# A change to a kernel

A Trainium2 kernel in raw Bass. Each change is traced through the code before it is run; then its result is given, and at the end why.

## The inputs

From the reference program:

~~~python
kernel_name = 'mk_gnn_ffn_d2_gnn_r16_4bb171'
~~~

The reference program's inputs, by name, type and shape:

~~~text
x: float32 [6250, 256]
src: int32 [100000]
dst: int32 [100000]
edge_attr_4: float32 [100000, 4]
edge_weight: float32 [100000]
L0_gnn_W1: float32 [256, 512]
L0_gnn_b1: float32 [512]
L0_gnn_W2: float32 [512, 256]
L0_gnn_b2: float32 [256]
L0_ffn_router_w: float32 [8, 256]
L0_ffn_w1: float32 [8, 256, 256]
L0_ffn_b1: float32 [8, 256]
L0_ffn_w2: float32 [8, 256, 256]
L0_ffn_b2: float32 [8, 256]
L1_gnn_mlp_w: float32 [5, 512, 256]
L1_gnn_mlp_b: float32 [5, 256]
L1_gnn_ew1: float32 [5, 1, 128]
L1_gnn_ew2: float32 [5, 3, 128]
L1_gnn_bn_g: float32 [5, 256]
L1_gnn_bn_b: float32 [5, 256]
L1_ffn_W_gat: float32 [256, 16]
L1_ffn_att_src: float32 [4, 4]
L1_ffn_att_dst: float32 [4, 4]
L1_ffn_b_gat: float32 [16]
L1_ffn_ln_gamma: float32 [16]
L1_ffn_ln_beta: float32 [16]
L1_ffn_W1: float32 [4, 256, 512]
L1_ffn_b1: float32 [4, 512]
L1_ffn_W2: float32 [4, 512, 256]
L1_ffn_b2: float32 [4, 256]
L1_ffn_edge_index: int32 [2, 65536]
~~~

## The kernel

This version passes the check below. Parts that the changes do not touch are left out, as marked.

~~~python
from contextlib import ExitStack
import concourse.bass as bass
from concourse import mybir
F32 = mybir.dt.float32
I32 = mybir.dt.int32
BF16 = mybir.dt.bfloat16
F16 = mybir.dt.float16
ALU = mybir.AluOpType
ACT = mybir.ActivationFunctionType
AX = mybir.AxisListType
ds = bass.ds
P = 128
N, D = 6250, 256
NT = -(-N // P)
NP = NT * P
FB = D // P
# ... lines 17 to 32 left out
LAYERS = 5
HEADS, XD = 4, 4
HX = HEADS * XD
# ... lines 36 to 39 left out
START = 1
TW = D + 4
AW = HEADS + HX
TRI = 3 * HEADS
GAW = AW + TRI // 2
# ... lines 45 to 52 left out
RA, RC, RD = 3, 6, 2
HW_N = 16
HCODES = HW_N * P
# ... lines 56 to 59 left out
NQ = LQ + HQ
# ... lines 61 to 75 left out
class Chain:
    def __init__(self, eng, sem, base=0):
        self.eng, self.sem, self.n = eng, sem, base
    def __call__(self, ins, wait=True):
# ... lines 80 to 83 left out
def hold(eng):
    eng.nop(nofuse=True)
class Shared:
    pass
class Space:
    def __init__(self, nc, ctx, sems, name):
        self.nc, self.ctx, self.sems, self.name = nc, ctx, sems, name
    def sb(self, name, shape, dt=F32):
        return self.ctx.enter_context(self.nc.sbuf_tensor(f"{self.name}_{name}", shape, dt))[:]
    def ps(self, name, shape):
        return self.ctx.enter_context(self.nc.psum_tensor(f"{self.name}_{name}", shape, F32))[:]
    def sem(self, name, dma=False, pool_dma=False):
        handle = self.nc.alloc_semaphore(f"{self.name}_{name}")
        if not pool_dma:
            self.sems.append(handle)
        if not (dma or pool_dma):
            self.nc.sync.sem_inc(handle, START)
        return handle
class Sort:
    def __init__(self, sp, sh, T, nchunks, key, rec, row, cw, one, cuts=(), keys=NT, win=None):
        parts, self.one, self.keys = P, one, keys
        self.sh, self.parts, self.T, self.nchunks = sh, parts, T, nchunks
# ... lines 106 to 111 left out
        self.by = self.win
# ... lines 113 to 116 left out
        self.after = sp.sb("after", [keys, nchunks])
# ... lines 118 to 123 left out
        self.link, self.summed, self.turned = sp.sem("link"), sp.sem("summed"), sp.sem("turned")
        self.after_done, self.winsum, self.rows_done = sp.sem("after_done"), sp.sem("winsum"), sp.sem("rows_done")
        self.part_done = sp.sem("part_done")
    def dve(self, nc, dve):
        sh, parts = self.sh, self.parts
        link = Chain(dve, self.link)
# ... lines 130 to 136 left out
        before, keys = link.n, self.keys
# ... lines 138 to 144 left out
        nc.vector.sem_inc(self.counted, 1)
        dve.wait_ge(self.summed, START + 1)
        link = Chain(dve, self.link, before + keys)
# ... lines 148 to 151 left out
        nc.vector.sem_inc(self.ends_done, 1)
# ... lines 153 to 164 left out
        sh = self.sh
# ... lines 166 to 174 left out
    def _place(self, nc, dve, link, t0, t1, more):
        sh, parts, n_t, before = self.sh, self.parts, t1 - t0, link.n
# ... lines 177 to 203 left out
        link = Chain(dve, self.link, before + keys * per)
# ... lines 205 to 213 left out
        nc.vector.sem_inc(self.part_done, 1)
        return link
    def pe(self, nc, pe):
        sh, parts = self.sh, self.parts
# ... lines 218 to 222 left out
        sh = self.sh
# ... lines 224 to 231 left out
class PackedSort(Sort):
    def __init__(self, sp, sh, T, key, rec, row, one, rows, srcs, win):
# ... lines 234 to 236 left out
        self.by, self.srcs = sp.sb("by", [P, T]), srcs
# ... lines 238 to 245 left out
        self.begun = self.after[:, 0:NQ // U]
# ... lines 247 to 249 left out
        self.total, self.before = sp.sb("total", [P, 1]), self.sums[:, 3 * P:3 * P + 1]
        self.at, self.over = sp.sb("at", [P, HW_N]), sp.sb("over", [P, HW_N])
        self.totalled, self.ranked = sp.sem("totalled"), sp.sem("ranked")
    def _mark(self, nc, dve, link):
        sh, row = self.sh, slice(PAIR_ROW, PAIR_ROW + 1)
# ... lines 255 to 279 left out
        nc.vector.sem_inc(self.totalled, 1)
# ... lines 281 to 289 left out
    def _tables(self, nc, dve, link):
        sh, keys, row = self.sh, self.keys, slice(PAIR_ROW, PAIR_ROW + 1)
# ... lines 292 to 311 left out
        nc.vector.sem_inc(self.marked, 1)
# ... lines 313 to 317 left out
        nc.vector.sem_inc(self.after_done, 1)
# ... lines 319 to 324 left out
        nc.vector.sem_inc(self.rows_done, 1)
# ... lines 326 to 328 left out
        nc.vector.sem_inc(self.rows_done, 1)
# ... lines 330 to 340 left out
        nc.tensor.matmul(self.before, self.sh.below, self.total, start=True, stop=True).then_inc(self.ranked, 1)
        super().pe(nc, pe)
    def _tables_pe(self, nc, pe):
        sh, keys = self.sh, self.keys
# ... lines 345 to 349 left out
        for n, by in enumerate((sh.ones[0:keys, :], self.split)):
# ... lines 351 to 357 left out
        nc.tensor.matmul(self.wide[:, 0:NQ // U], self.split, self.begun, start=True, stop=True).then_inc(self.winsum, 1)
class Scatter:
    def __init__(self, sp, T, row, rec, table, last_lanes=P):
        self.T, self.row, self.rec, self.table, self.last_lanes = T, row, rec, table, last_lanes
        self.written = [sp.sem(f"written{h}", pool_dma=True) for h in range(RINGS)]
# ... lines 363 to 387 left out
class Gather:
    def __init__(self, sp, nchunks, nodes, table, width, place=True):
        self.table, self.width = table, width
        self.turns = nchunks // SU
        self.nodes = nodes
        self.rows = [sp.sb(f"rows{s}", [P, U, width]) for s in range(S)] if place else None
        self.here = [sp.sem(f"here{s}", pool_dma=True) for s in range(S)]
        self.used = sp.sem("used")
# ... lines 396 to 405 left out
class Aggregate:
    def __init__(self, sp, sh, g, edges, cw, agg, agge=None, place=True, by=None):
        self.by = by
        self.sh, self.g, self.edges, self.cw, self.agg, self.agge = sh, g, edges, cw, agg, agge
        self.hot = [sp.sb(f"hot{s}", [P, U, P]) for s in range(S)] if place else None
        self.turns = g.turns
        self.hot_ready = sp.sem("hot_ready")
        self.bank = [sp.ps(f"bank{u}", [P, 512]) for u in range(U)]
        self.added = [sp.sem(f"added{u}") for u in range(U)]
        if agge is not None:
            self.edge_added = sp.sem("edge_added")
# ... lines 417 to 441 left out
    def _sums(self, nc, dve, it, i, s, edge_terms):
        for u, w in enumerate(windows_of(nc, mybir.EngineType.DVE, self.cw, i * SU + s * U, U)):
            dve.wait_ge(self.g.used, START + it * SU + (s * U + u + 1 + AHEAD))
            dve.wait_ge(self.added[(u - 1) % U], START + it * S + s + (u > 0))
            to = self.agg[:, :, ds(w * P, P)]
            prod = self.bank[u][:, 0:D].rearrange("p (f n) -> p f n", f=FB)
            nc.vector.tensor_tensor(to, to, prod, ALU.add).then_inc(self.added[u], 1)
# ... lines 449 to 473 left out
class PairAggregate(Aggregate):
    HALVES = 2
    def __init__(self, sp, sh, g, sort_tables, agg, agge, place, weight, listed, by, flat):
        rows = sort_tables[PAIR_ROW:PAIR_ROW + 1, :].bitcast(I32)
        super().__init__(sp, sh, g, None, rows[:, 0:NPR], agg, agge, place=False, by=by)
        self.flat, self.listed = flat, listed
        self.slots, self.land = rows[:, PAIR_SLOT:PAIR_SLOT + NPR], rows[:, PAIR_LAND:PAIR_LAND + NPR // U]
        self.free = rows[:, PAIR_FREE:PAIR_FREE + NQ // U]
        self.place, self.weight = place, weight
        self.near = [sp.sb(f"near{h}", [P, U, TW]) for h in range(self.HALVES)]
        self.attr = [sp.sb(f"attr{h}", [P, U, 4]) for h in range(self.HALVES)]
        self.raw = sp.sb("raw", [P, SU, RC])
        self.raw_here = [sp.sem(f"raw_here{s}", dma=True) for s in range(S)]
        self.landed, self.copied, self.attr_made = sp.sem("landed"), sp.sem("copied"), sp.sem("attr_made")
# ... lines 488 to 490 left out
    def dve(self, nc, dve, l, edge_terms, after_set):
        turns = self.turns_in(l)
        self._matrices(nc, dve, l, 0, 0, edge_terms)
        for i in range(turns):
            for s in range(S):
                if s + 1 < S:
                    self._matrices(nc, dve, l, i, s + 1, edge_terms)
                elif i + 1 < turns:
                    self._matrices(nc, dve, l, i + 1, 0, edge_terms)
                self._sums(nc, dve, pairs_before(l) // SU + i, i, s, edge_terms)
                after_set(i, s)
# ... lines 502 to 519 left out
        it = pairs_before(l) // SU + i
# ... lines 521 to 553 left out
    def sp(self, nc, sp, l, edge_terms):
        turns, turn0 = chunks_in(l) // SU, chunks_before(l) // SU
        def relay(i, s):
# ... lines 557 to 561 left out
            nc.sync.sem_inc(self.landed, 1)
# ... lines 563 to 583 left out
class Blocks:
    RING, LEAD = 3, 32
    def __init__(self, sp, sh, rows, take, table):
        tables = rows[PAIR_ROW:PAIR_ROW + 1, :].bitcast(I32)
        self.sh, self.table = sh, table
        self.windows, self.end = tables[:, LP:NPR], tables[:, PAIR_END:PAIR_END + NT]
        self.source, self.cell = take(P, HP), take(P, HP)
        self.codes = take(P, HCODES // 2).bitcast(F16)
        self.src_hot = [take(P, P // 2).bitcast(BF16) for _ in range(self.RING)]
        self.cell_hot = [take(P, HCODES // 2).bitcast(BF16) for _ in range(self.RING)]
        self.kept = [take(P, HCODES // 2).bitcast(F16) for _ in range(2)]
        self.zero = take(P, 1)
        self.bank = sp.ps("bank", [P, 2 * HCODES])
        self.clear, self.hots, self.paired = sp.sem("clear"), sp.sem("hots"), sp.sem("paired")
        self.taken, self.ready, self.zeroed = sp.sem("taken"), sp.sem("ready"), sp.sem("zeroed")
        self.stored = [sp.sem(f"stored{j}", dma=True) for j in range(2)]
# ... lines 600 to 605 left out
    def dve(self, nc, dve):
        nc.vector.memset(self.zero, 0.0).then_inc(self.zeroed, 1)
        for j in range(2):
            nc.vector.memset(self.half(j), 0.0).then_inc(self.clear, 1)
        for n in range(HW_N):
            ins = nc.vector.tensor_scalar(self.codes[:, n * P:(n + 1) * P], self.sh.iota, float(n * P), None, ALU.add)
        ins.then_inc(self.ready, 1)
        dve.wait_ge(self.ready, START + 1)
        for n in range(HP):
            j = n % self.RING
            if n >= self.RING:
                dve.wait_ge(self.paired, START + n - self.RING + 1)
                hold(dve)
            nc.vector.tensor_scalar(self.src_hot[j], self.codes[:, 0:P], self.source[:, n:n + 1], None, ALU.is_equal)
            nc.vector.tensor_scalar(self.cell_hot[j], self.codes, self.cell[:, n:n + 1], None,
                                    ALU.is_equal).then_inc(self.hots, 1)
# ... lines 622 to 633 left out
    def act(self, nc, act):
        act.wait_ge(self.zeroed, START + 1)
# ... lines 636 to 650 left out
    def sp(self, nc, sp):
        for w in range(NT):
            sp.wait_ge(self.taken, START + w + 1)
            hold(sp)
            sp.dma_start(self.table[w], self.kept[w % 2]).then_inc(self.stored[w % 2], 16)
        for j in range(2):
            sp.wait_ge(self.stored[j], len(range(j, NT, 2)) * 16)
class Dense:
# ... lines 659 to 664 left out
    def __init__(self, sp, sh, rows, table, blocks, banks):
        tables = rows[PAIR_ROW:PAIR_ROW + 1, :].bitcast(I32)
        self.sh, self.table, self.blocks, self.bank = sh, table, blocks, banks
        self.at = tables[:, PAIR_HEAVY:PAIR_HEAVY + HW_N]
        flat = sh.h.rearrange("p f n -> p (f n)")
        words, slot = HW_N * 3 * D // 2, self.SPAN * HCODES // 2
        self.thirds = flat[:, 0:words].bitcast(BF16).rearrange("p (k q d) -> p k q d", k=HW_N, q=3)
        self.slot = [flat[:, words + j * slot:words + (j + 1) * slot].bitcast(F16).rearrange(
            "p (w c) -> p w c", w=self.SPAN) for j in range(2)]
        at = words + 2 * slot - HW_N * D
        self.fresh = flat[:, at:at + HW_N * D].rearrange("p (k d) -> p k d", k=HW_N)
        self.fresh_here = sp.sem("dense_fresh_here", dma=True)
        self.here = [sp.sem(f"dense_here{j}", dma=True) for j in range(2)]
        self.cut, self.split = sp.sem("dense_cut"), sp.sem("dense_split")
        self.summed = sp.sem("dense_summed")
        self.scaled, self.joined = sp.sem("dense_scaled"), sp.sem("dense_joined")
# ... lines 681 to 687 left out
    def load_table(self, nc, act, l):
        for k0 in range(0, HW_N, 4):
            windows = numbers_of(nc, mybir.EngineType.Activation, self.at, k0, 4, NT - 1)
            for k, w in enumerate(windows):
                act.dma_start(self.fresh[:, k0 + k, :],
                              self.table[ds(w * P, P), 0:D]).then_inc(self.fresh_here, 16)
    def load_blocks(self, nc, act, l, g):
        n = self.width(g)
        act.dma_start(self.slot[g % 2][:, 0:n, :],
                      self.blocks[g * self.SPAN:g * self.SPAN + n].rearrange("w p c -> p w c")).then_inc(self.here[g % 2], 16)
# ... lines 698 to 732 left out
    def dve(self, nc, dve, l, i, s, settled):
# ... lines 734 to 747 left out
        for u in units:
# ... lines 749 to 754 left out
            to = self.sh.agg[:, f, at:at + n]
            nc.vector.tensor_tensor(to, to, bank, ALU.add).then_inc(self.joined, 1)
# ... lines 757 to 759 left out
class Grow:
    HB1, HB2, PRES, SLOTS1, SLOTS2, HIDS = 4, 2, 3, 3, 4, 4
    LEAD, COST1, COST2 = 64, 5.0, 1.76
    def __init__(self, sp, sh, spare, room, x0, both, x2, first, router, mixture):
        self.sh, self.tok, self.x0, self.both, self.x2 = sh, sh.agg, x0, both, x2
# ... lines 765 to 767 left out
        weights = sp.sb("weights", [P, FB * self.HB1 * P + self.HB1 * D])
# ... lines 769 to 785 left out
        self.first_here, self.head_here = sp.sem("first_here", dma=True), sp.sem("head_here", dma=True)
        self.x_here = [sp.sem(f"x_here{j}", dma=True) for j in range(2)]
        self.biases_here = sp.sem("biases_here", dma=True)
        self.expert_here = [sp.sem(f"expert_here{e}", dma=True) for e in range(XB)]
        self.both_stored = [sp.sem(f"both_stored{j}", dma=True) for j in range(2)]
        self.base_here = [sp.sem(f"base_here{j}", dma=True) for j in range(3)]
        self.x2_stored = [sp.sem(f"x2_stored{j}", dma=True) for j in range(3)]
# ... lines 793 to 800 left out
        self.link = sp.sem("link")
# ... lines 802 to 804 left out
    def sp(self, nc, sp):
        w1, b1, w2, b2 = self.first
        sp.dma_start(self.v1, w1.rearrange("(f p) h -> p f h", p=P)).then_inc(self.first_here, 16)
        sp.dma_start(self.c1, b1.rearrange("(b p) -> p b", p=P),
                     allow_slow_non_contiguous=True).then_inc(self.first_here, 16)
# ... lines 810 to 813 left out
        for f in range(FB):
            sp.dma_start(self.head[:, f, :], self.router[:, f * P:(f + 1) * P].rearrange("e p -> p e"),
                         allow_slow_non_contiguous=True).then_inc(self.head_here, 16)
        w1, b1, w2, b2 = self.mixture
        sp.dma_start(self.b1, b1.rearrange("e (b p) -> p (e b)", p=P),
                     allow_slow_non_contiguous=True).then_inc(self.biases_here, 16)
# ... lines 820 to 848 left out
        sh = self.sh
# ... lines 850 to 1111 left out
class LastFfn:
    def __init__(self, sp, sh, tok, HB, w1, b1, w2, b2, share, base, out, parts, take):
        self.tok, self.HB, self.d, self.share, self.base, self.out = tok, HB, (w1, b1, w2, b2), share, base, out
        self.parts = parts
        tiles = [take(P, GT, D) for _ in range(7)] + [sp.sb("tile", [P, GT, D])]
        self.acc, self.old = tiles[0:2], [tiles[2 + 2 * n:4 + 2 * n] for n in range(len(parts))]
        self.w1, self.w2 = sp.sb("w1", [P, FB, HB * P]), sp.sb("w2", [P, HB, D])
        self.b1, self.b2 = sp.sb("b1", [P, HB]), sp.sb("b2", [P, D])
        self.hid = [sp.sb(f"hid{j}", [P, HB, GW]) for j in range(2)]
        self.pre = [sp.ps(f"pre{j}", [P, 2, 512]) for j in range(2)]
        self.y = [sp.ps(f"y{j}", [P, 512]) for j in range(4)]
        self.loaded = sp.sem("loaded", dma=True)
        self.here, self.stored = ([sp.sem(f"{n}{j}", dma=True) for j in range(2)] for n in ("here", "stored"))
        self.pre_done, self.act_done, self.y_done = sp.sem("pre_done"), sp.sem("act_done"), sp.sem("y_done")
        self.y_used, self.part_added, self.link = sp.sem("y_used"), sp.sem("part_added"), sp.sem("link")
    def sp_load(self, nc, sp):
        w1, b1, w2, b2 = self.d
        sp.dma_start(self.w1, w1.rearrange("(f p) h -> p f h", p=P)).then_inc(self.loaded, 16)
        sp.dma_start(self.b1, b1.rearrange("(b p) -> p b", p=P), allow_slow_non_contiguous=True).then_inc(self.loaded, 16)
        sp.dma_start(self.w2, w2.rearrange("(b p) d -> p b d", p=P)).then_inc(self.loaded, 16)
        sp.dma_start(self.b2, b2.partition_broadcast(P)).then_inc(self.loaded, 16)
    def sp(self, nc, sp):
        rows = self.out.shape[0] - (NG - 1) * GW
        whole, rest = rows // P, rows % P
        def load(g):
# ... lines 1137 to 1140 left out
            for old, (table, _) in zip(self.old, self.parts):
                sp.dma_start(old[j], group_rows(table, g)).then_inc(self.here[j], 16)
# ... lines 1143 to 1158 left out
    def pe(self, nc, pe):
        HB = self.HB
# ... lines 1161 to 1181 left out
        pe.wait_ge(self.loaded, 4 * 16)
# ... lines 1183 to 1187 left out
    def act(self, nc, act):
        act.wait_ge(self.loaded, 4 * 16)
# ... lines 1190 to 1198 left out
    def dve(self, nc, dve):
        terms = len(self.parts) + 1
        dve.wait_ge(self.loaded, 4 * 16)
# ... lines 1202 to 1220 left out
class Norm:
    def __init__(self, sp, sh, src, normed=None, both=None, tok=None, head=None, head_out=None, add=None,
                 summed=None, depth=2):
        self.sh, self.src, self.normed, self.both, self.tok = sh, src, normed, both, tok
# ... lines 1225 to 1231 left out
        self.here = [sp.sem(f"here{j}", dma=True) for j in range(depth)]
        self.link, self.stored = sp.sem("link"), sp.sem("stored")
# ... lines 1234 to 1254 left out
    def sp(self, nc, sp):
        def load(g, j):
            sp.dma_start(self.x[j % self.depth], group_rows(self.src, g)).then_inc(self.here[j % self.depth], 16)
# ... lines 1258 to 1287 left out
    def dve(self, nc, dve):
        def group(g, j, i, last):
# ... lines 1290 to 1320 left out
            else:
                nc.vector.sem_inc(self.out_done, 1)
# ... lines 1323 to 1379 left out
class Degree:
    COLS = 16
    STEPS = -(-E1T // COLS)
    def __init__(self, sp, sh, win, rec, out):
        self.sh, self.win, self.rec, self.place, self.out = sh, win, rec, rec[:, :, 1], out
        bf = mybir.dt.bfloat16
        self.in_win = [sp.sb(f"in_win{j}", [P, self.COLS, NT], bf) for j in range(2)]
        self.in_place = [sp.sb(f"in_place{j}", [P, self.COLS, P], bf) for j in range(2)]
        self.away_win, self.away = sp.sb("away_win", [P, self.COLS, NT], bf), sp.sb("away", [P, self.COLS, P], bf)
        self.low, self.dinv = sp.sb("low", [NT, P]), sp.sb("dinv", [NT, P])
        bank = sp.ps("bank", [P, 512])
        self.deg, self.col = bank[0:NT, 0:P], bank[:, P:P + NT]
        self.squared, self.made, self.counted = sp.sem("squared"), sp.sem("made"), sp.sem("counted")
        self.floored, self.some_done, self.root_done = sp.sem("floored"), sp.sem("some_done"), sp.sem("root_done")
        self.inverted = sp.sem("inverted")
        self.dinv_done, self.turned = sp.sem("dinv_done"), sp.sem("turned")
        self.stored = sp.sem("stored", dma=True)
# ... lines 1397 to 1399 left out
        sh = self.sh
# ... lines 1401 to 1421 left out
    def act_step(self, nc, act, i):
# ... lines 1423 to 1431 left out
        for to, away in ((self.in_win[j], self.away_win), (self.in_place[j], self.away)):
            ins = nc.scalar.activation(to[:, 0:n, :], away[:, 0:n, :], ACT.Relu, bias=self.sh.ones[:, 0:1], scale=-1.0)
# ... lines 1434 to 1438 left out
        nc.scalar.activation(self.dinv, self.dinv, ACT.Sqrt).then_inc(self.root_done, 1)
    def sp(self, nc, sp):
# ... lines 1441 to 1454 stand in the diff
        self.a = PairAggregate(sp, sh, self.g, *pairs, by=sh.dinv_row, flat=place)
        self.g.rows = [place[:, s * U * TW:(s + 1) * U * TW].rearrange("p (u w) -> p u w", u=U) for s in range(S)]
# ... lines 1457 to 1465 stand in the diff
        self.tab = [tabled[:, k, 0:D] for k in range(2)] + [bank[:, 0:D] for bank in self.a.bank]
        self.ntab = len(self.tab)
        self.edge_banks = [self.own[:, o, 0:HW] for o in range(FB)] + [bank[:, 0:HW] for bank in self.a.bank]
# ... lines 1469 to 1476 stand in the diff
        self.ew_made, self.ew_kept = sp.sem("ew_made"), sp.sem("ew_kept")
        self.own_done, self.own_added = sp.sem("own_done"), sp.sem("own_added")
        self.dense = Dense(sp, sh, rows, table, blocks, [self.own[:, o, :] for o in range(FB)] +
# ... lines 1480 to 1482 left out
        return l * self.TILES
    def own_at(self, l, i, s):
# ... lines 1485 to 1504 stand in the diff
                sp.wait_ge(self.row_done, START + l * NT + t1)
                hold(sp)
                at = t0 % self.RING
                sp.dma_start(self.table[t0 * P:t1 * P, 0:words].rearrange("(t p) d -> p t d", p=P),
                             self.rows[:, at:at + t1 - t0, 0:words]).then_inc(self.stored[n], 16)
            self.a.sp(nc, sp, l, l == 0)
# ... lines 1511 to 1522 stand in the diff
                    ins = nc.scalar.activation(sh.agg[:, f, m * HW:(m + 1) * HW], self.zero.to_broadcast([P, HW]),
                                               ACT.Identity, bias=self.b[:, l * FB + f:l * FB + f + 1])
# ... lines 1525 to 1533 left out
        for l in range(LAYERS):
# ... lines 1535 to 1545 left out
            self.a.act(nc, act, l, l == 0, self.zero, before_set)
# ... lines 1547 to 1558 left out
    def pool(self, nc, pool):
        nc.gpsimd.memset(self.agge, 0.0).then_inc(self.edge_clear, 1)
        at = GROW_D + SPREAD_D + BUILD_D
        self.scat.pool(nc, pool, at, at + FIRST_D)
        at = at + FIRST_D
        for l in range(LAYERS):
# ... lines 1565 to 1568 left out
            if l + 1 < LAYERS:
                self.scat.pool(nc, pool, at, at + PER_D[l])
                at = at + PER_D[l]
    def pe(self, nc, pe):
        sh = self.sh
        nc.tensor.sem_inc(self.g.used, AHEAD)
        nc.tensor.sem_inc(self.a.edge_added, U)
        def nodes(l):
            w = self.w
            pe.wait_ge(self.w_here, (l + 1) * 16)
# ... lines 1579 to 1588 left out
            for f in range(FB):
                ins = nc.tensor.matmul(self.ewp, self.ewt[:, l, f, :], w[:, FB + f, :], start=(f == 0),
                                       stop=(f == FB - 1))
            ins.then_inc(self.ew_made, 1)
        def own(l, m):
            pe.wait_ge(self.own_added, START + self.own_base(l) + m)
            hold(pe)
            for o in range(FB):
# ... lines 1597 to 1600 left out
                if l:
                    ins = nc.tensor.matmul(self.own[:, o, 0:HW], self.ewm[:, o * P:(o + 1) * P],
                                           self.agge[:, ds(m * HW, HW)], start=False, stop=True)
            ins.then_inc(self.own_done, 1)
        def edge(m):
            for o in range(FB):
                n = m * FB + o
                if n >= len(self.edge_banks):
# ... lines 1609 to 1615 stand in the diff
                pe.wait_ge(self.ew_kept, START + l + 1)
            for i in range(self.a.turns_in(l)):
                for s in range(S):
# ... lines 1619 to 1629 left out
                    pe.wait_ge(self.a.added[b], START + NPR // U)
                for m in range(self.TILES):
                    edge(m)
# ... lines 1633 to 1641 stand in the diff
            for t0, t1, n in self.STORES:
                if l or t0 >= self.RING:
                    dve.wait_ge(self.stored[t0 // GT % 2], START + (l * self.STORED[t0 // GT % 2] +
# ... lines 1645 to 1656 left out
            nc.vector.tensor_copy(self.ewm, self.ewp).then_inc(self.ew_kept, 1)
# ... lines 1658 to 1684 left out
        for l in range(LAYERS):
# ... lines 1686 to 1708 left out
            link(nc.vector.tensor_tensor(sh.scale, self.bn_g[:, l * FB:(l + 1) * FB], self.rstd, ALU.mult))
            link(nc.vector.tensor_tensor(self.part, self.mv[:, :, 0], sh.scale, ALU.mult))
            nc.vector.tensor_tensor(sh.shift, self.bn_b[:, l * FB:(l + 1) * FB], self.part,
# ... lines 1712 to 1720 left out
class Shares:
    def __init__(self, sp, v, E, all_first, share, tiles=None):
        self.v, self.E, self.all_first, self.share = v, E, all_first, share
        if tiles is None:
            tiles = [sp.sb(n, [P, NT, E]) for n in ("rank", "cmp", "ex")] + [sp.sb(n, [P, NT]) for n in ("most", "total")]
        self.rank, self.cmp, self.ex, self.most, self.total = tiles
        self.low_done, self.ex_done = sp.sem("gate_low"), sp.sem("gate_ex")
    def dve(self, nc, dve, link):
        E = self.E
        wide = lambda x: x.rearrange("p (t o) -> p t o", o=1).to_broadcast([P, NT, E])
        link(nc.vector.tensor_reduce(self.most, self.v, AX.X, ALU.max))
        nc.vector.tensor_tensor(self.ex, self.v, wide(self.most), ALU.subtract).then_inc(self.low_done, 1)
        dve.wait_ge(self.ex_done, START + 1)
        if self.all_first:
            link(nc.vector.tensor_reduce(self.total, self.ex, AX.X, ALU.add))
            link(nc.vector.reciprocal(self.total, self.total))
            link(nc.vector.tensor_tensor(self.ex, self.ex, wide(self.total), ALU.mult))
        top2(nc, link, self.ex if self.all_first else self.v, self.rank, self.cmp, E)
        link(nc.vector.scalar_tensor_tensor(self.share, self.rank, 1.5, self.ex, ALU.is_lt, ALU.mult))
        link(nc.vector.tensor_reduce(self.total, self.share, AX.X, ALU.add))
        link(nc.vector.tensor_scalar(self.total, self.total, 1e-12, None, ALU.max))
        link(nc.vector.reciprocal(self.total, self.total))
        link(nc.vector.tensor_tensor(self.share, self.share, wide(self.total), ALU.mult))
# ... lines 1744 to 1746 left out
class Tail:
    EARLY, ALL = 2, 3
    HB = 4
# ... lines 1750 to 1758 left out
    def __init__(self, sp, sh, h16, table, edges, cw, share, d, weights, ys, room):
        self.sh, self.h16, self.table, self.edges, self.cw, self.d = sh, h16, table, edges, cw, d
        self.share, self.ys = share, ys
        self.w1, self.w2, self.b1, self.b2 = weights
        self.pairs = NC2 // (2 * V)
# ... lines 1764 to 1802 left out
        self.loaded, self.stored = sp.sem("loaded", dma=True), sp.sem("stored", dma=True)
# ... lines 1804 to 1823 left out
    def sp(self, nc, sp):
        for n, src in enumerate(self.d):
            sp.dma_start(self.att[:, n, :], src.partition_broadcast(P)).then_inc(self.loaded, 16)
        sp.wait_ge(self.rows_ready, START + 1)
        hold(sp)
        sp.dma_start(self.table.rearrange("(t p) w -> p t w", p=P), self.row).then_inc(self.stored, 16)
        for g in range(0, NG):
            for e in range(self.EARLY):
                sp.wait_ge(self.y_kept, START + (self.unit(g, e) + 1) * GT)
                hold(sp)
                sp.dma_start(group_rows(self.ys[e], g), self.keep).then_inc(self.y_stored, 16)
        for g in range(0, NG):
            sp.wait_ge(self.y_kept, START + (self.unit(g, self.EARLY) + 1) * GT)
            hold(sp)
            sp.dma_start(group_rows(self.ys[self.EARLY], g), self.keep).then_inc(self.y_stored, 16)
        sp.wait_ge(self.y_stored, START + NG * self.ALL * 16)
# ... lines 1840 to 1865 left out
        sh = self.sh
# ... lines 1867 to 1932 left out
        sh = self.sh
# ... lines 1934 to 2037 left out
    def _max(self, nc, dve, c, w, red):
        dve.wait_ge(self.reduced, START + c + 2)
        dve.wait_ge(self.maxed, START + c)
        to = self.top[:, ds(w, 1), :]
        nc.vector.tensor_tensor(to, to, red, ALU.max).then_inc(self.maxed, 1)
    def dve(self, nc, dve):
        sh = self.sh
        link = Chain(dve, self.link)
        dve.wait_ge(self.loaded, 5 * 16)
# ... lines 2047 to 2052 left out
        for n, to in ((0, self.row[:, :, 0:HEADS]), (1, self.node[:, :, 0:HEADS])):
# ... lines 2054 to 2076 left out
        nc.vector.sem_inc(self.reduced, 1)
        nc.vector.sem_inc(self.consts, 1)
# ... lines 2079 to 2145 left out
        def add(k, h, last=False):
# ... lines 2147 to 2149 left out
            for u, w in enumerate(windows):
                dve.wait_ge(self.summed, START + k * V + u)
                to = self.sums[:, ds(w, 1), :].rearrange("p o c -> p (o c)")
                nc.vector.tensor_tensor(to, to, self.pd[h][:, u * 32:u * 32 + AW], ALU.add).then_inc(self.summed, 1)
# ... lines 2154 to 2214 left out
class AddTurned:
    def __init__(self, sp, sh, table):
        self.sh, self.table = sh, table
        self.x = [sp.sb(f"x{j}", [P, D]) for j in range(2)]
        self.turn = sp.ps("turn", [P, 512])[:, 0:D]
        self.here = [sp.sem(f"here{j}", dma=True) for j in range(2)]
        self.turned, self.added = sp.sem("turned"), sp.sem("added")
    def sp(self, nc, sp):
        def load(t, j, n):
            sp.wait_ge(self.turned, START + t - 1) if n is None else sp.wait_ge(self.turned, START)
            hold(sp)
            sp.dma_start(self.x[j], self.table[ds(t * P, P), :]).then_inc(self.here[j], 16)
        load(0, 0, 0)
        load(1, 1, 0)
        for i in range(1, NT // 2):
            for j in range(2):
                load(i * 2 + j, j, None)
        load(NT - 1, (NT - 1) % 2, None)
# ... lines 2233 to 2241 left out
    def dve(self, nc, dve, t):
        dve.wait_ge(self.turned, START + t + 1)
        hold(dve)
        to = self.sh.agg[:, :, ds(t * P, P)]
        nc.vector.tensor_tensor(to, to, self.turn.rearrange("p (f n) -> p f n", f=FB), ALU.add).then_inc(self.added, 1)
class Spread:
    FROM = LQ // P
    def __init__(self, sp, sh, take, numbers, srcs, pair_q, pair_w, place, source, cell):
        self.sh, self.numbers, self.pair_q, self.pair_w, self.place = sh, numbers, pair_q, pair_w, place
        self.srcs, self.blocks = srcs[:, self.FROM * P:NQ], (source, cell)
# ... lines 2252 to 2263 left out
        self.made, self.taken, self.link, self.coded = sp.sem("made"), sp.sem("taken"), sp.sem("link"), sp.sem("coded")
# ... lines 2265 to 2292 left out
    def _codes(self, nc, link):
        sh, code, i, j = self.sh, self.code, self.code_i, self.code_j
# ... lines 2295 to 2303 left out
        nc.vector.sem_inc(self.coded, 1)
    def dve(self, nc, dve):
        dve.wait_ge(self.numbered, START + 1)
        link = Chain(dve, self.link)
# ... lines 2308 to 2331 left out
def program(nc, x, src, dst, edge_attr_4, edge_weight, L0_gnn_W1, L0_gnn_b1, L0_gnn_W2, L0_gnn_b2, L0_ffn_router_w,
# ... lines 2333 to 2335 left out
    table = lambda name, shape: nc.dram_tensor(name, shape, F32, kind="Internal").ap()
    x0, xn0, both1, x2, x3 = (table(n, [NP, D]) for n in ("x0", "xn0", "both1", "x2", "x3"))
    listA, listC, listD = (table(n, [P * c, r]) for n, c, r in
                           (("listA", NC1, RA), ("listC", NQ, RC), ("listD", NC2, RD)))
    dinv = table("dinv", [NT, P])
    nodesC, nodesD = table("nodesC", [NP, TW]), table("nodesD", [NP, GAW])
    blocks = nc.dram_tensor("blocks", [NT, P, HCODES], F16, kind="Internal").ap()
    parts_y = [table(f"part_y{e}", [NP, D]) for e in range(Tail.ALL)]
    lanes = lambda lst: lst.rearrange("(p c) w -> p (c w)", p=P)
    with ExitStack() as whole:
        sb = lambda name, shape, dt=F32: whole.enter_context(nc.sbuf_tensor(name, shape, dt))[:]
        sh = Shared()
        rows = sb("rows", [P, NP])
        cwD = rows[64:65, 0:NC2].bitcast(I32)
        sh.agge = rows[0:4, :]
        sh.h, sh.agg = sb("h", [P, FB, NP]), sb("agg", [P, FB, NP])
        sh.ident, sh.iota, sh.ones = (sb(n, [P, P]) for n in ("ident", "iota", "ones"))
        sh.wincol = sb("wincol", [P, 2 * NT])
        sh.src_count, sh.first = sb("src_count", [P, NT]), sb("first", [P, 1])
        sh.scale, sh.shift, sh.dinv_col = sb("scale", [P, FB]), sb("shift", [P, FB]), sb("dinv_col", [P, NT])
# ... lines 2356 to 2376 left out
        sh.chunkrow, sh.below = take(P, max(NC1, NPR)), take(P, P)
# ... lines 2378 to 2391 left out
        def setup(space):
# ... lines 2393 to 2397 left out
            zero = sp_.sb("zero", [NP - N, D])
            src_here, loaded = sp_.sem("src_here", dma=True), sp_.sem("loaded", dma=True)
            stored, listA_here = sp_.sem("stored", dma=True), sp_.sem("listA_here", dma=True)
            const, padded, recs, ready = (sp_.sem(n) for n in ("const", "padded", "recs", "ready"))
            ended = sp_.sem("ended")
            def load(sp, to, of, done):
                whole, rest = of[0:E1W * P], of[E1W * P:E1]
                if len(of.shape) == 1:
                    sp.dma_start(to[:, 0:E1W], whole.rearrange("(p t) -> p t", p=P)).then_inc(done, 16)
                    sp.dma_start(to[0:E1R, E1W:E1T], rest.rearrange("(p t) -> p t", t=1)).then_inc(done, 16)
                else:
                    sp.dma_start(to[:, 0:E1W, :], whole.rearrange("(p t) w -> p t w", p=P)).then_inc(done, 16)
                    sp.dma_start(to[0:E1R, E1W, :], rest).then_inc(done, 16)
            with nc.Block() as block:
                @block.sync
                def _(sp):
# ... lines 2414 to 2419 left out
                    for n, to in ((0, from_sb), (1, to_sb)):
                        sp.dma_start(to, L1_ffn_edge_index[n].rearrange("(p t) -> p t",
                                                                                      p=P)).then_inc(loaded, 16)
# ... lines 2423 to 2428 left out
                    sp.dma_start(x0[N:NP, :], zero).then_inc(stored, 16)
# ... lines 2430 to 2434 left out
                def _(pool):
# ... lines 2436 to 2453 left out
                    nc.gpsimd.memset(zero, 0.0).then_inc(padded, 1)
# ... lines 2455 to 2472 left out
                def _(act):
                    act.wait_ge(loaded, 8 * 16)
# ... lines 2475 to 2491 left out
        def place_first(space):
            norm = Norm(space("norm"), sh, x0, normed=xn0, depth=1)
            with ExitStack() as psum:
                numbers = space("numbers")
                bank, numbers_made = numbers.ps("bank", [P, 512]), numbers.sem("made")
                one = bank[:, 0:1]
                sortC = PackedSort(space("sortC"), sh, E1T, dst_sb, recC, rowC, one, rows, src_sb, winC)
                sortD = Sort(space("sortD"), sh, E2T, NC2, to_sb, recD, rowD, cwD, one)
# ... lines 2500 to 2521 left out
        def first_sums(space):
            sp_ = space("sums")
            edges = sp_.sb("edges", [P, NC1, RA])
            g = Gather(space("gather"), NC1, lambda c: edges.bitcast(I32)[:, c, 0:1], xn0, D)
            a = Aggregate(space("agg"), sh, g, edges, cwA, sh.agg)
            add = AddTurned(space("add"), sh, xn0)
            deg = Degree(space("deg"), sh, winC, recC, dinv)
            here, zeroed = sp_.sem("here", dma=True), sp_.sem("zeroed")
            with nc.Block() as block:
                @block.sync
                def _(sp):
                    sp.dma_start(edges.rearrange("p c w -> p (c w)"), lanes(listA)).then_inc(here, 16)
# ... lines 2534 to 2546 left out
                def _(dve):
                    nc.vector.memset(sh.agg, 0.0).then_inc(zeroed, 1)
                    dve.wait_ge(zeroed, START + 1)
# ... lines 2550 to 2558 left out
                def _(pe):
                    nc.tensor.sem_inc(g.used, AHEAD)
# ... lines 2561 to 2576 left out
        def dense(space, ffn, pool_part=None, ones=None):
# ... lines 2578 to 2600 left out
        def grow_rows(space):
            row = lambda a: a.rearrange("(o m) -> o m", o=1)
            grow = Grow(space("grow"), sh, cut(sh.h, spare_from), rows[:, PAIR_W + NPR:], x0, both1, x2,
# ... lines 2604 to 2606 left out
            with nc.Block() as block:
# ... lines 2608 to 2614 left out
                def _(pool):
                    scatC.pool(nc, pool, 0, E1T, grow.reached)
                    scatC.pool_done(pool)
                    nc.gpsimd.dma_start(listed.rearrange("p c w -> p (c w)"), lanes(listC)).then_inc(listed_here, 16)
# ... lines 2619 to 2626 left out
        def messages(space):
            sp_ = space("msg")
            edges = sp_.sb("edges", [P, NQ], I32)
# ... lines 2630 to 2635 stand in the diff
                listed = take(P, NQ, RC)
                source, cell = take(P, HP), take(P, HP)
                spread = Spread(space2("spread"), sh, take, listed[:, :, 1], listed.bitcast(I32)[:, :, 0],
                                rows[:, PAIR_Q:PAIR_Q + NPR], rows[:, PAIR_W:PAIR_W + NPR], place, source, cell)
                with nc.Block() as block:
# ... lines 2641 to 2646 stand in the diff
                        act.wait_ge(listed_here, 16)
                        hold(act)
                        nc.scalar.copy(edges, listed.bitcast(I32)[:, :, 0])
# ... lines 2650 to 2654 left out
                    @block.tensor
                    def _(pe):
                        pe.wait_ge(listed_here, 16)
# ... lines 2658 to 2663 stand in the diff
            with ExitStack() as part:
                build = Blocks(Space(nc, part, sp_.sems, "msg_blocks"), sh, rows, cut(sh.agg, NQ * RC), blocks)
                with nc.Block() as block:
# ... lines 2667 to 2676 left out
                    def _(pe):
                        build.pe(nc, pe)
                    @block.vector
# ... lines 2680 to 2687 stand in the diff
                    layers.sp(nc, sp)
                @block.scalar
# ... lines 2690 to 2700 left out
        def last_mixture(space):
            sp_ = space("gat")
            share = sp_.sb("share", [P, NT, XD])
            with ExitStack() as part:
                space2 = lambda n: Space(nc, part, sp_.sems, "gat_" + n)
                q = space2("in")
                h16, edges = q.sb("h16", [P, NT, HX]), q.sb("edges", [P, NC2, RD])
# ... lines 2708 to 2710 left out
                here, edges_here, listed = q.sem("here", dma=True), q.sem("edges_here", dma=True), q.sem("listed")
                with ExitStack() as part1:
# ... lines 2713 to 2715 left out
                    with nc.Block() as block:
                        @block.sync
                        def _(sp):
                            sp.dma_start(head, L1_ffn_W_gat.rearrange("(f p) m -> p f m", p=P)).then_inc(here, 16)
                            sp.dma_start(b1, L1_ffn_b1[0:Tail.ALL].rearrange("e (b p) -> p (e b)", p=P),
                                         allow_slow_non_contiguous=True).then_inc(here, 16)
# ... lines 2722 to 2728 left out
                            sp.dma_start(edges.rearrange("p c w -> p (c w)"),
# ... lines 2730 to 2732 left out
                        def _(pool):
                            scatD.pool(nc, pool, GROW_D + SPREAD_D + BUILD_D + FIRST_D + sum(PER_D), E2T)
                            scatD.pool_done(pool)
                            nc.gpsimd.sem_inc(listed, 1)
# ... lines 2737 to 2746 left out
                tail = Tail(space2("att"), sh, h16, nodesD, edges, cwD, share,
# ... lines 2748 to 2766 left out
            ffn = LastFfn(space("ffn"), sh, sh.h, 4, L1_ffn_W1[Tail.ALL], L1_ffn_b1[Tail.ALL], L1_ffn_W2[Tail.ALL],
                          L1_ffn_b2[Tail.ALL], share[:, :, Tail.ALL:XD], x3, out,
                          [(parts_y[e], share[:, :, e:e + 1]) for e in range(Tail.ALL)], cut(sh.agg))
            dense(space, ffn)
# ... lines 2771 to 2774 left out
_INS = ['x', 'src', 'dst', 'edge_attr_4', 'edge_weight', 'L0_gnn_W1', 'L0_gnn_b1', 'L0_gnn_W2', 'L0_gnn_b2',
        'L0_ffn_router_w', 'L0_ffn_w1', 'L0_ffn_b1', 'L0_ffn_w2', 'L0_ffn_b2', 'L1_gnn_mlp_w', 'L1_gnn_mlp_b',
        'L1_gnn_ew1', 'L1_gnn_ew2', 'L1_gnn_bn_g', 'L1_gnn_bn_b', 'L1_ffn_W_gat', 'L1_ffn_att_src', 'L1_ffn_att_dst',
# ... lines 2778 to 2794 left out
~~~

## The check

Each version is built for the chip and then run in the instruction-level simulator with its race detector on. The run must end, and the outputs must be finite and agree with the reference within bounds. A version can fail by a data race, a semaphore race, a deadlock, NaN or inf, wrong values, a read of memory that it has not written, or a refusal by the build. The simulator fills memory that was never written with NaN and refuses most reads of bytes that still belong to an earlier tile.

## Change 1, to the kernel above

~~~diff
--- before.py
+++ after.py
@@ -1441,14 +1441,42 @@
         sp.wait_ge(self.dinv_done, START + 1)
         sp.dma_start(self.out, self.dinv).then_inc(self.stored, 16)
         sp.wait_ge(self.stored, 16)
+class LayerWeights:
+    def __init__(self, sp, mlp_w, mlp_b, ew1, ew2, bn_g, bn_b):
+        self.d = mlp_w, mlp_b, ew1, ew2, bn_g, bn_b
+        self.w = sp.sb("w", [P, 2 * FB, D])
+        self.ewt, self.b = sp.sb("ewt", [P, LAYERS, FB, 4]), sp.sb("b", [P, LAYERS * FB])
+        self.bn_g, self.bn_b = (sp.sb(n, [P, LAYERS * FB]) for n in ("bn_g", "bn_b"))
+        self.loaded, self.ew_clear = sp.sem("loaded", dma=True), sp.sem("ew_clear")
+        self.w_here = sp.sem("w_here", dma=True)
+    LOADED = (3 + 1 + LAYERS) * 16
+    def mix(self, sp, l):
+        sp.dma_start(self.w, self.d[0][l].rearrange("(k p) d -> p k d", p=P)).then_inc(self.w_here, 16)
+    def dve(self, nc, dve):
+        nc.vector.memset(self.ewt, 0.0).then_inc(self.ew_clear, 1)
+    def sp(self, nc, sp):
+        mlp_w, mlp_b, ew1, ew2, bn_g, bn_b = self.d
+        self.mix(sp, 0)
+        for to, src in ((self.b, mlp_b), (self.bn_g, bn_g), (self.bn_b, bn_b)):
+            sp.dma_start(to, src.rearrange("l (f p) -> p (l f)", p=P),
+                         allow_slow_non_contiguous=True).then_inc(self.loaded, 16)
+        sp.wait_ge(self.ew_clear, START + 1)
+        hold(sp)
+        sp.dma_start(self.ewt[:, :, 0, 3], ew1.rearrange("l k p -> p (l k)"),
+                     allow_slow_non_contiguous=True).then_inc(self.loaded, 16)
+        for l in range(LAYERS):
+            sp.dma_start(self.ewt[:, l, 1, 0:3], ew2[l].rearrange("k p -> p k"),
+                         allow_slow_non_contiguous=True).then_inc(self.loaded, 16)
 class Layers:
     TILES = NP // HW
     LAST = N - (NP // HW - 1) * HW
     RING = 2 * GT
     STORES = [(g * GT, g * GT + GT, g % 2) for g in range(NG - 1)] + [(NT - GT, NT - 3, 0), (NT - 3, NT, 2)]
     STORED = (4, 3, 1)
-    def __init__(self, sp, sh, scat, edges, pairs, table, blocks, mlp_w, mlp_b, ew1, ew2, bn_g, bn_b):
-        self.sh, self.scat, self.d, self.table = sh, scat, (mlp_w, mlp_b, ew1, ew2, bn_g, bn_b), table
+    def __init__(self, sp, sh, scat, edges, pairs, table, blocks, given):
+        self.sh, self.scat, self.given, self.table = sh, scat, given, table
+        self.w, self.ewt, self.b, self.bn_g, self.bn_b = given.w, given.ewt, given.b, given.bn_g, given.bn_b
+        self.loaded, self.w_here = given.loaded, given.w_here
         self.g = FromList(sp, NQ, lambda c: edges[:, c:c + 1], table, TW, place=False)
         self.agge, rows = sh.agge, pairs[0]
         place = sp.sb("place", [P, S * U * TW])
@@ -1457,9 +1485,7 @@
         self.rows = place[:, 0:self.RING * TW].rearrange("p (t w) -> p t w", t=self.RING)
         hots = sp.sb("hots", [P, S * U * P])
         self.a.hot = [hots[:, s * U * P:(s + 1) * U * P].rearrange("p (u n) -> p u n", u=U) for s in range(S)]
-        self.w = sp.sb("w", [P, 2 * FB, D])
-        self.ewt, self.ewm = sp.sb("ewt", [P, LAYERS, FB, 4]), sp.sb("ewm", [4, D])
-        self.b, self.bn_g, self.bn_b = (sp.sb(n, [P, LAYERS * FB]) for n in ("b", "bn_g", "bn_b"))
+        self.ewm = sp.sb("ewm", [4, D])
         self.stats, self.mv = sp.sb("stats", [P, FB, self.TILES, 6]), sp.sb("mv", [P, FB, 2])
         self.rstd, self.part, self.zero = sp.sb("rstd", [P, FB]), sp.sb("part", [P, FB]), sp.sb("zero", [P, 1])
         self.own, tabled = sp.ps("own", [P, FB, 512]), sp.ps("tabled", [P, 2, 512])
@@ -1469,8 +1495,7 @@
         self.edge_made, self.edge_joined = sp.sem("edge_made"), sp.sem("edge_joined")
         self.ewp = tabled[0:4, 0, 0:D]
         self.link, self.var_done, self.root_done = sp.sem("link"), sp.sem("var_done"), sp.sem("root_done")
-        self.loaded, self.ew_clear = sp.sem("loaded", dma=True), sp.sem("ew_clear")
-        self.w_here = sp.sem("w_here", dma=True)
+        self.zeroed, self.begun = sp.sem("zeroed"), sp.sem("begun", dma=True)
         self.normed, self.cleared, self.edge_clear = sp.sem("normed"), sp.sem("cleared"), sp.sem("edge_clear")
         self.tab_done, self.row_done = sp.sem("tab_done"), sp.sem("row_done")
         self.stored = [sp.sem(f"stored{n}") for n in range(3)]
@@ -1485,20 +1510,7 @@
         n = i * S + s if l else (i if s == S - 1 else self.TILES)
         return n if n < self.TILES else None
     def sp(self, nc, sp):
-        mlp_w, mlp_b, ew1, ew2, bn_g, bn_b = self.d
-        def weights(l):
-            sp.dma_start(self.w, mlp_w[l].rearrange("(k p) d -> p k d", p=P)).then_inc(self.w_here, 16)
-        weights(0)
-        for to, src in ((self.b, mlp_b), (self.bn_g, bn_g), (self.bn_b, bn_b)):
-            sp.dma_start(to, src.rearrange("l (f p) -> p (l f)", p=P),
-                         allow_slow_non_contiguous=True).then_inc(self.loaded, 16)
-        sp.wait_ge(self.ew_clear, START + 1)
-        hold(sp)
-        sp.dma_start(self.ewt[:, :, 0, 3], ew1.rearrange("l k p -> p (l k)"),
-                     allow_slow_non_contiguous=True).then_inc(self.loaded, 16)
-        for l in range(LAYERS):
-            sp.dma_start(self.ewt[:, l, 1, 0:3], ew2[l].rearrange("k p -> p k"),
-                         allow_slow_non_contiguous=True).then_inc(self.loaded, 16)
+        nc.sync.sem_inc(self.begun, 1)
         for l in range(LAYERS):
             words = D if l else TW
             for t0, t1, n in self.STORES:
@@ -1511,12 +1523,12 @@
             if l + 1 < LAYERS:
                 sp.wait_ge(self.own_done, START + self.own_base(l) + self.TILES)
                 hold(sp)
-                weights(l + 1)
-    LOADED = (3 + 1 + LAYERS) * 16
+                self.given.mix(sp, l + 1)
     def act(self, nc, act):
         sh = self.sh
-        act.wait_ge(self.loaded, self.LOADED)
-        act.wait_ge(self.ew_clear, START + 1)
+        act.wait_ge(self.begun, 1)
+        act.wait_ge(self.loaded, LayerWeights.LOADED)
+        act.wait_ge(self.zeroed, START + 1)
         def clear(l):
             for m in range(self.TILES):
                 for f in range(FB):
@@ -1609,7 +1621,8 @@
                     pe.wait_ge(self.edge_joined, START + n + 1 - len(self.edge_banks))
                 nc.tensor.matmul(self.edge_banks[n % len(self.edge_banks)], self.ewm[:, o * P:(o + 1) * P],
                                  self.agge[:, m * HW:(m + 1) * HW], start=True, stop=True).then_inc(self.edge_made, 1)
-        pe.wait_ge(self.loaded, self.LOADED)
+        pe.wait_ge(self.begun, 1)
+        pe.wait_ge(self.loaded, LayerWeights.LOADED)
         for l in range(LAYERS):
             nodes(l)
             if l:
@@ -1633,9 +1646,9 @@
     def dve(self, nc, dve):
         sh = self.sh
         link = Chain(dve, self.link)
-        link(nc.vector.memset(self.zero, 0.0))
-        nc.vector.memset(self.ewt, 0.0).then_inc(self.ew_clear, 1)
-        dve.wait_ge(self.loaded, self.LOADED)
+        nc.vector.memset(self.zero, 0.0).then_inc(self.zeroed, 1)
+        dve.wait_ge(self.begun, 1)
+        dve.wait_ge(self.loaded, LayerWeights.LOADED)
         dve.wait_ge(self.edge_clear, START + 1)
         def node_rows(l):
             per = [0, 0, 0]
@@ -2630,6 +2643,8 @@
             place, weight = sp_.sb("place", [P, NPR]), sp_.sb("weight", [P, NPR])
             sh.dinv_row = sp_.sb("dinv_row", [P, NP])
             here = sp_.sem("here", dma=True)
+            given = LayerWeights(space("given"), L1_gnn_mlp_w, L1_gnn_mlp_b, L1_gnn_ew1, L1_gnn_ew2, L1_gnn_bn_g,
+                                 L1_gnn_bn_b)
             with ExitStack() as part:
                 space2 = lambda n: Space(nc, part, sp_.sems, "msg_" + n)
                 take = cut(sh.agg)
@@ -2641,6 +2656,7 @@
                     @block.sync
                     def _(sp):
                         sp.dma_start(sh.dinv_row, dinv.rearrange("t p -> (t p)").partition_broadcast(P)).then_inc(here, 16)
+                        given.sp(nc, sp)
                         sp.wait_ge(here, 16)
                     @block.scalar
                     def _(act):
@@ -2658,6 +2674,7 @@
                         spread.pe(nc, pe)
                     @block.vector
                     def _(dve):
+                        given.dve(nc, dve)
                         dve.wait_ge(listed_here, 16)
                         hold(dve)
                         spread.dve(nc, dve)
@@ -2680,8 +2697,7 @@
                     def _(dve):
                         build.dve(nc, dve)
             layers = Layers(space("layers"), sh, scatD, edges, (rows, sh.agg, sh.agge, place, weight,
-                            listC.rearrange("(p c) w -> p c w", p=P)), nodesC, blocks, L1_gnn_mlp_w, L1_gnn_mlp_b, L1_gnn_ew1,
-                            L1_gnn_ew2, L1_gnn_bn_g, L1_gnn_bn_b)
+                            listC.rearrange("(p c) w -> p c w", p=P)), nodesC, blocks, given)
             with nc.Block() as block:
                 @block.sync
                 def _(sp):
~~~

### Trace

1. Hunks in order.
 - New class `LayerWeights`: SBUF `w`, `ewt`, `b`, `bn_g`, `bn_b`; semaphores `loaded`, `ew_clear`, `w_here`; methods `mix`, `dve`, `sp`.
 - `Layers.__init__` takes `given` and aliases those buffers plus `loaded` and `w_here`; `self.d` goes.
 - `Layers` keeps only `ewm` as its own allocation from that group.
 - Semaphores `zeroed` (with START) and `begun` (no START) are new.
 - `Layers.sp` loses the weight loads, gains `sem_inc(self.begun, 1)`, and uses `self.given.mix(sp, l + 1)`.
 - `act`, `pe` and `dve` wait on `begun`, then on `loaded`; `act` also waits on `zeroed`.
 - `dve` no longer memsets `ewt` and no longer chains the memset of `zero`.
 - `messages` builds `given` before the Spread part, runs `given.sp` and `given.dve` in that block, and passes `given` on.

2. Count on `loaded`. The loop over `b`, `bn_g`, `bn_b` gives 3 DMAs, `ew1` gives 1, and `for l in range(LAYERS)` gives 5. That is 9 * 16 = 144, and `LOADED = (3 + 1 + LAYERS) * 16` = 144. The semaphore is created with `dma=True`, so it has no START. Three engines wait for the full total, so no partial sum from several DMAs in flight can satisfy a wait. The Trainium skill's DMA page warns about intermediate counts being ambiguous; 144 is the full count.

3. Can `w_here` be met by the wrong increment? `mix(0)` brings 16. `nodes(0)` on the tensor engine waits for `(l + 1) * 16` = 16. `mix(1)` is issued after `wait_ge(self.own_done, START + own_base(0) + TILES)`, which the tensor engine raises after its first-layer work on `w`. The value goes to 32 for layer 1, and to 80 for layer 4; `l + 1 < LAYERS` stops after `mix(4)`. At most one load is in flight, and no overwrite precedes the reads that `own_done` covers.

4. Does the early load deadlock the Spread block? Sync issues the `dinv_row` DMA, `mix(0)`, three loads, then waits for `ew_clear >= START + 1` = 2. START comes from sync at allocation, which stands before the block in sync's program. The other 1 comes from `given.dve`, the first vector work in that block, ahead of `dve.wait_ge(listed_here, 16)`. Nothing on the vector side must wait for sync first. After that sync issues six more DMAs and reaches `wait_ge(here, 16)`, which counts only the `dinv_row` DMA. No cycle appears.

5. `ewt` bytes. The memset covers all of `[P, LAYERS, FB, 4]`; the DMAs write `[:, :, 0, 3]` and `[:, l, 1, 0:3]`. These are disjoint columns, and all come after the wait on `ew_clear`. The tensor engine reads `self.ewt[:, l, f, :]` after `loaded >= 144`; the last six increments can only follow the memset. Each byte is written, and the order memset, DMA, read holds without the old position inside `Layers.dve`.

6. Does anything free or reuse the new buffers while DMAs are still in flight past the Spread block? `given` uses `space("given")`, outside `ExitStack() as part`, so closing the Spread and Blocks parts does not release it. Spread and Blocks draw their large buffers from `cut(sh.agg)`, a different tensor. The DMAs may finish during Blocks without touching its memory. Reads by vector and scalar engines of `b`, `bn_g`, `bn_b` come after the wait on `loaded`.

7. Earlier owners of those addresses: `grow_rows` tensors, whose block has ended before `messages`. The DMA into `listed` is tracked by `listed_here`; `messages` takes `listed` from `sh.agg`, not from the new range. `edges`, `place` and `weight` were already allocated and used at this point. The exact handling at the end of a stage is left out.

8. Space. `w` is 4 * 256 * 4 = 4096 bytes, `ewt` 5 * 2 * 4 * 4 = 160, the three vectors 3 * 40 = 120: 4376 bytes per partition, now alive earlier. In the Layers block the same 4376 were already there. Layers also has `place`, `hots`, `near`, `attr` and `raw`, while Spread and Blocks mostly live inside `sh.agg`, so the peak stays in Layers. Some Spread allocations are not printed, and the total cannot be formed.

9. What does `begun` stand in for? Formerly `loaded` needed sync DMAs in the Layers block, so passing it proved that sync had issued the START increments of that stage's semaphores. Now `loaded` may already be 144 at entry. Could a wait such as `dve.wait_ge(self.stored...)` or one on `g.used` then be met before START is ordered? `nc.sync.sem_inc(self.begun, 1)` stands first in `Layers.sp`, after every allocation, and `act`, `pe` and `dve` each wait for 1. `begun` has `dma=True`, so it starts at 0 and sync alone raises it; threshold 1 has one source. Sequencer increments from one queue run in order, so START increments precede it. Had it been an ordinary semaphore, START itself would have met the wait; it is not.

10. Work before `begun` includes `memset(self.zero)` with `zeroed`, `sem_inc(self.g.used, AHEAD)`, `sem_inc(self.a.edge_added, U)`, and Pool's `edge_clear`. These are increments only; the latter three stood ahead of the old `loaded` wait as well. `zeroed` totals START + 1 = 2 and `act` waits for 2, needing both sources.

11. `zero` no longer passes through `link`. Readers printed are scalar activations, `self.zero.to_broadcast([P, HW])` and `self.a.act(..., self.zero, ...)`. Both follow `act.wait_ge(self.zeroed, START + 1)`, attached to the memset itself. A Vector reader would lack the old chained wait, but none is printed. `Chain(dve, self.link)` counts from its own `n`, so one fewer link shifts increments and thresholds together.

12. Names and semaphore budget. `self.b`, `self.bn_g`, `self.bn_b`, `self.w`, `self.ewt` exist as aliases; `self.ew_clear`, `self.d` and `self.LOADED` disappear from all printed uses in Layers. Two semaphores are added against the 256 on the core, of which some are reserved. The total is not printed. No new operand type appears: the same DMAs stay on sync, the same memsets on vector.

13. Weighing. No certain fault emerged. The riskiest new access is the tensor engine reading `w` and `ewt` filled two blocks earlier; `w_here >= 16` and `loaded >= 144` close it, while `begun` restores the order with the START increments. Remaining doubt lies in left-out uses of `zero` or `link`, and in stage-end handling. The forecast is a pass.

Verdict before the run: it passes the check (chance of passing: 87 in 100).

### Result

The version passed the check.

## Why change 1 passed

A near version failed with a semaphore race:

~~~text
SemaphoreRace: DVE (I-139732) waits for semaphore $129 p5_layers_tab_done >= 2, which can be met by PE (I-115081) (incremented it to 1), PE (I-115083) (incremented it to 2) and also by PE (I-115081) (incremented it to 1), PE (I-115083) (incremented it to 2), PE (I-115085) (incremented it to 3), PE (I-115087) (incremented it to 4), PE (I-115089) (incremented it to 5), PE (I-115091) (incremented it to 7): on hardware the wait may pass after either.
~~~

From that version to this one:

~~~diff
--- before.py
+++ after.py
@@ -1496,5 +1496,5 @@
         self.ewp = tabled[0:4, 0, 0:D]
         self.link, self.var_done, self.root_done = sp.sem("link"), sp.sem("var_done"), sp.sem("root_done")
-        self.zeroed = sp.sem("zeroed")
+        self.zeroed, self.begun = sp.sem("zeroed"), sp.sem("begun", dma=True)
         self.normed, self.cleared, self.edge_clear = sp.sem("normed"), sp.sem("cleared"), sp.sem("edge_clear")
         self.tab_done, self.row_done = sp.sem("tab_done"), sp.sem("row_done")
@@ -1511,4 +1511,5 @@
         return n if n < self.TILES else None
     def sp(self, nc, sp):
+        nc.sync.sem_inc(self.begun, 1)
         for l in range(LAYERS):
             words = D if l else TW
@@ -1526,4 +1527,5 @@
     def act(self, nc, act):
         sh = self.sh
+        act.wait_ge(self.begun, 1)
         act.wait_ge(self.loaded, LayerWeights.LOADED)
         act.wait_ge(self.zeroed, START + 1)
@@ -1620,4 +1622,5 @@
                 nc.tensor.matmul(self.edge_banks[n % len(self.edge_banks)], self.ewm[:, o * P:(o + 1) * P],
                                  self.agge[:, m * HW:(m + 1) * HW], start=True, stop=True).then_inc(self.edge_made, 1)
+        pe.wait_ge(self.begun, 1)
         pe.wait_ge(self.loaded, LayerWeights.LOADED)
         for l in range(LAYERS):
@@ -1645,4 +1648,5 @@
         link = Chain(dve, self.link)
         nc.vector.memset(self.zero, 0.0).then_inc(self.zeroed, 1)
+        dve.wait_ge(self.begun, 1)
         dve.wait_ge(self.loaded, LayerWeights.LOADED)
         dve.wait_ge(self.edge_clear, START + 1)
~~~

The riskiest point is that the weight loads left the `Layers` block. Ordinary semaphores get START (1) from `self.nc.sync.sem_inc(handle, START)`, and thresholds such as START + 1 = 2 assume it has landed. The old loads were issued by sync after those increments, so a passed wait on `loaded` proved START for all three waiting engines. With the loads in the Spread block, `loaded` can be 144 before sync reaches the START increments of `Layers`.

The near version lacks exactly the `begun` lines. Its message says DVE's wait for `tab_done >= 2` can be met by PE increments to 1 and 2, or by PE increments to 1 through 5 and then 7. Two PE increments without START meet the wait that should mean START plus one. The skipped 6 is likely sync's START.

Here `nc.sync.sem_inc(self.begun, 1)` follows the allocations in sync's program, and `act`, `pe` and `dve` each hold `wait_ge(self.begun, 1)` before the layer loop. PE therefore cannot raise `tab_done` before START. `begun` is made with `dma=True`, so it gets no START and 1 has a single source. The deciding rule, that an increment the wait does not count, but that could meet it in place of one it counts, must be ordered after the wait or after the increments it counts, START among them, fits the code and the message.

On a chip. No chip run of this version is shown, and a pass in the simulator leaves that open.

The trace in hindsight. The forecast was right. Step 9 decided it: it named what the old wait on `loaded` proved and why `begun` must start at 0. Its recounts hold: 9 * 16 = 144, `w_here` up to 80, 4096 + 160 + 120 = 4376 bytes. Step 10 is false in "These are increments only": `memset(self.zero, 0.0)` and Pool's `memset(self.agge, 0.0)` write SBUF. Step 7 is false in "already allocated and used": `edges`, `place` and `weight` are allocated there, but their printed uses come later, in the Spread block and after. Steps 7, 8, 11 and 12 lean on left-out lines for earlier owners, space, readers of `zero` and the semaphore total; the pass settles those doubts for the simulator and build only.

To carry over. When loads whose completion wait also proved that sync had issued a stage's START increments move to an earlier block, check that each increment which a wait on those semaphores does not count, but which could meet it in place of one it counts, is still ordered after that wait or after the increments it counts, START among them. One way is for the raising engine to wait first on something sync issues after START, on a semaphore that itself starts at 0.
